# A change to a kernel

A Trainium2 kernel in raw Bass. Each change is traced through the code before it is run; then its result is given, and at the end why.

## The kernel

This version passes the check below.

~~~python
from contextlib import ExitStack
import concourse.bass as bass
from concourse import mybir
F32 = mybir.dt.float32
F32R = mybir.dt.float32r
I32 = mybir.dt.int32
U32 = mybir.dt.uint32
ALU = mybir.AluOpType
ACT = mybir.ActivationFunctionType
def bass_dlrm_tower(nc, ids, dense, tables, small_ids, small_tables, w1_pairs, w1_dense, w2, params, out):
    P = 128
    B, D = dense.shape
    NT = len(tables)
    NL = len(small_tables)
    F = NT + NL + 1
    TILES = B // P
    SLOT = 32
    NS = P // SLOT
    NQ = P // NS
    HALF = (F - 1) // 2
    KP = w1_pairs.shape[0]
    NKP = w1_pairs.shape[1]
    H1 = w1_pairs.shape[2]
    H2 = w2.shape[2]
    J1, J2 = H1 // P, H2 // P
    GF = 4
    groups = [list(range(a, min(a + GF, NT))) for a in range(0, NT, GF)]
    NG = len(groups)
    QC = 8
    NCH = NQ // QC
    QB = 4
    KR = 125
    LK = [tbl.shape[0] // KR for tbl in small_tables]
    LKMAX = max(LK)
    RAW, OH = 3, 8
    assert all(k * KR == tbl.shape[0] for k, tbl in zip(LK, small_tables))
    def onehots_before(i):
        return sum(LK[:i])
    with ExitStack() as ctx:
        def sb(name, shape, dt=F32):
            return ctx.enter_context(nc.sbuf_tensor(name, shape, dt))
        def psum(name, shape):
            return ctx.enter_context(nc.psum_tensor(name, shape, F32))
        def sem(name):
            return ctx.enter_context(nc.semaphore(name))
        ids_sb = sb("ids_sb", [P, TILES, NT], I32)
        x_sb = sb("x_sb", [P, TILES, D])
        rows = sb("rows", [P, 2, NT, D])
        small_ids_sb = sb("small_ids_sb", [P, RAW, B], I32)
        table_sb = sb("table_sb", [P, RAW, LKMAX, D])
        table_hi = sb("table_hi", [P, 2, LKMAX, D], F32R)
        table_lo = sb("table_lo", [P, 2, LKMAX, D], F32R)
        onehot = sb("onehot", [P, OH, B], F32R)
        row_no_i = sb("row_no_i", [P, len(set(LK)), LKMAX], I32)
        row_no = sb("row_no", [P, len(set(LK)), LKMAX])
        ident = sb("ident", [P, P])
        featT = sb("featT", [P, TILES, NQ, NS, SLOT])
        xT = sb("xT", [P, TILES, P])
        gram = sb("gram", [P, 2, NQ, F])
        gramT = sb("gramT", [P, 2, F + HALF, SLOT])
        pairs = sb("pairs", [P, 2, F, HALF])
        pairsT = sb("pairsT", [P, 2, NKP, P])
        w1p_sb = sb("w1p_sb", [P, NKP, H1])
        w1d_sb = sb("w1d_sb", [P, 2, H1])
        w1x = sb("w1x", [P, H1])
        w2_sb = sb("w2_sb", [P, J1, H2])
        par_sb = sb("par_sb", [P, J1 + J2 + J2])
        h1T = sb("h1T", [P, 2, J1, P])
        h2T = sb("h2T", [P, 2, J2, P])
        y_sb = sb("y_sb", [1, P, TILES])
        tr_ps = psum("tr_ps", [P, 2, GF, P])
        gram_ps = psum("gram_ps", [P, 2, 2, 512])
        mlp_ps = psum("mlp_ps", [P, 2, 512])
        ids_in, x_in, w1p_in, w1d_in, w2_in, par_in = map(sem, (
            "ids_in", "x_in", "w1p_in", "w1d_in", "w2_in", "par_in"))
        rows_in = [[sem(f"rows_in_{t}_{g}") for g in range(NG)] for t in range(TILES)]
        ident_zero, ident_ready, pad_zero = sem("ident_zero"), sem("ident_ready"), sem("pad_zero")
        w1x_ready = sem("w1x_ready")
        table_in = [sem(f"table_in_{i}") for i in range(NL)]
        small_ids_in = [sem(f"small_ids_in_{i}") for i in range(NL)]
        iota_done, row_no_ready = sem("iota_done"), sem("row_no_ready")
        hi_ready, lo_ready, onehot_made = sem("hi_ready"), sem("lo_ready"), sem("onehot_made")
        onehot_used, lookup_stored = sem("onehot_used"), sem("lookup_stored")
        tr_done = sem("tr_done")
        dense_slot, tr_stored = sem("dense_slot"), sem("tr_stored")
        gram_done = sem("gram_done")
        diag_act, diag_dve = sem("diag_act"), sem("diag_dve")
        gramT_ready, pairs_ready = sem("gramT_ready"), sem("pairs_ready")
        pairsT_done, pairsT_ready = sem("pairsT_done"), sem("pairsT_ready")
        h1_done, h1_ready = sem("h1_done"), sem("h1_ready")
        h2_done, h2_ready = sem("h2_done"), sem("h2_ready")
        y_done, y_ready, y_out = sem("y_done"), sem("y_ready"), sem("y_out")
        LAST = TILES - 1
        def h1_block(t, j):
            if t == LAST:
                return (tr_ps[:, 0, 0, :], tr_ps[:, 1, 0, :], gram_ps[:, 0, 0, 0:P], gram_ps[:, 0, 1, 0:P])[j]
            return mlp_ps[:, j % 2, (j // 2) * P:(j // 2 + 1) * P]
        def turn(t, g):
            return 1 + t * NG + g
        block = ctx.enter_context(nc.Block())
        @block.sync
        def _(sp):
            def small_table(i):
                if i >= RAW:
                    sp.wait_ge(onehot_made, onehots_before(i - RAW + 1))
                src = small_tables[i].rearrange("(p k) d -> p k d", p=KR)
                for part in (slice(0, KR // 16 * 16), slice(KR // 16 * 16, KR)):
                    sp.dma_start(table_sb[part, i % RAW, 0:LK[i], :], src[part]).then_inc(table_in[i], 16)
                every = bass.AP(small_ids.tensor, small_ids[i:i + 1, :].offset, [[0, P], [1, B]])
                sp.dma_start(small_ids_sb[:, i % RAW, :], every).then_inc(small_ids_in[i], 16)
            sp.dma_start(ids_sb[:, :, :], ids.rearrange("(p t) f -> p t f", t=TILES)).then_inc(ids_in, 16)
            small_table(0)
            sp.dma_start(x_sb[:, :, :], dense.rearrange("(p t) d -> p t d", t=TILES)).then_inc(x_in, 16)
            for i in range(1, NL):
                small_table(i)
            sp.dma_start(par_sb[:, :], params).then_inc(par_in, 16)
            sp.dma_start(w1d_sb[:, :, :], w1_dense).then_inc(w1d_in, 16)
            sp.dma_start(w1p_sb[0:KP, :, :], w1_pairs).then_inc(w1p_in, 16)
            sp.dma_start(w2_sb[:, :, :], w2).then_inc(w2_in, 16)
            sp.wait_ge(y_ready, TILES)
            sp.dma_start(out.rearrange("(a p t) o -> a p (t o)", a=1, t=TILES), y_sb[:, :, :]).then_inc(y_out, 16)
            sp.wait_ge(y_out, 16)
        @block.gpsimd
        def _(pool):
            nc.gpsimd.memset(ident[:, :], 0.0).then_inc(ident_zero, 1)
            pool.wait_ge(ident_zero, 1)
            nc.gpsimd.affine_select(out=ident[:, :], in_=ident[:, :], compare_op=ALU.not_equal, fill=1.0,
                                    base=0, pattern=[[-1, P]], channel_multiplier=1).then_inc(ident_ready, 1)
            for m, n in enumerate(sorted(set(LK))):
                last = nc.gpsimd.iota(row_no_i[:, m, :], pattern=[[1, LKMAX]], base=0, channel_multiplier=n)
            last.then_inc(iota_done, 1)
            pool.wait_ge(ids_in, 16)
            for t in range(TILES):
                for g, fs in enumerate(groups):
                    if t >= 2:
                        pool.wait_ge(tr_done, turn(t - 2, g) + 1)
                    for f in fs:
                        pool.indirect_dma_start(
                            out=rows[:, t % 2, f, :], out_offset=None, in_=tables[f][:, :],
                            in_offset=bass.IndirectOffsetOnAxis(ap=ids_sb[:, t, f:f + 1].bitcast(U32), axis=0),
                        ).then_inc(rows_in[t][g], 16)
        def store_features(copy, t, g, n):
            fs = groups[g]
            src = tr_ps[:, n % 2, 0:len(fs), :].rearrange("d f (s q) -> d f s q", s=NS)
            dst = featT[:, t, :, :, 1 + fs[0]:2 + fs[-1]].rearrange("d q s f -> d f s q")
            return copy(dst, src)
        def store_diagonal(copy, t, c, s):
            src = gram_ps[SLOT * s:SLOT * (s + 1), (t * NCH + c) % 2, :, 0:QB * NS * F]
            src = src.rearrange("p b (q r g) -> p b q r g", q=QB, r=NS)[:, :, :, s, :]
            dst = gram[SLOT * s:SLOT * (s + 1), t % 2, c * QC:(c + 1) * QC, :]
            return copy(dst.rearrange("p (b q) g -> p b q g", q=QB), src)
        @block.scalar
        def _(act):
            def features(t, g):
                n = turn(t, g)
                act.wait_ge(tr_done, n + 1)
                store_features(nc.scalar.copy, t, g, n).then_inc(tr_stored, 1)
            def diagonals(t, c):
                act.wait_ge(gram_done, t * NCH + c + 1)
                if c == 0 and t >= 2:
                    act.wait_ge(gramT_ready, t - 1)
                for s in (0, 1):
                    last = store_diagonal(nc.scalar.copy, t, c, s)
                last.then_inc(diag_act, 1)
            def hidden1(t):
                if t >= 2:
                    act.wait_ge(h2_done, J2 * (t - 1))
                for j in range(J1):
                    act.wait_ge(h1_done, t * J1 + j + 1)
                    nc.scalar.activation(h1T[:, t % 2, j, :], h1_block(t, j), ACT.Relu,
                                         bias=par_sb[:, j:j + 1]).then_inc(h1_ready, 1)
            def hidden2(t):
                if t >= 2:
                    act.wait_ge(y_done, t - 1)
                for j in range(J2):
                    act.wait_ge(h2_done, t * J2 + j + 1)
                    nc.scalar.activation(h2T[:, t % 2, j, :], mlp_ps[:, j, 0:P], ACT.Relu,
                                         bias=par_sb[:, J1 + j:J1 + j + 1]).then_inc(h2_ready, 1)
            def result(t):
                act.wait_ge(y_done, t + 1)
                nc.scalar.copy(y_sb[0:1, :, t], mlp_ps[0:1, 0, 0:P]).then_inc(y_ready, 1)
            def high_part(i):
                act.wait_ge(table_in[i], 32)
                if i >= 2:
                    act.wait_ge(onehot_used, onehots_before(i - 1))
                nc.scalar.copy(table_hi[0:KR, i % 2, 0:LK[i], :],
                               table_sb[0:KR, i % RAW, 0:LK[i], :]).then_inc(hi_ready, 1)
            def store_lookup(i):
                act.wait_ge(onehot_used, onehots_before(i + 1))
                dst = featT[:, :, :, :, 1 + NT + i].rearrange("d t q s -> d t s q")
                src = gram_ps[:, i % 2, 0, :].rearrange("d (t s q) -> d t s q", t=TILES, s=NS)
                nc.scalar.copy(dst, src).then_inc(lookup_stored, 1)
            high_part(0)
            act.wait_ge(tr_done, 1)
            act.wait_ge(dense_slot, 1)
            nc.scalar.copy(xT[:, :, :], tr_ps[:, 0, :, :]).then_inc(tr_stored, 1)
            for i in range(NL):
                if i + 1 < NL:
                    high_part(i + 1)
                store_lookup(i)
                features(i // NG, i % NG)
            for g in range(NG):
                if turn(0, g) > NL:
                    features(0, g)
            act.wait_ge(par_in, 16)
            for t in range(TILES):
                for c in range(NCH):
                    diagonals(t, c)
                    if t >= 1:
                        if c == 1:
                            hidden1(t - 1)
                        if c == 2:
                            hidden2(t - 1)
                        if c == 3:
                            result(t - 1)
                if t + 1 < TILES:
                    for g in range(NG):
                        if turn(t + 1, g) > NL:
                            features(t + 1, g)
            hidden1(LAST)
            hidden2(LAST)
            result(LAST)
        @block.vector
        def _(dve):
            def diagonals(t, c):
                dve.wait_ge(gram_done, t * NCH + c + 1)
                for s in (2, 3):
                    last = store_diagonal(nc.vector.tensor_copy, t, c, s)
                last.then_inc(diag_dve, 1)
            def arrange_pairs(t):
                dve.wait_ge(diag_dve, NCH * (t + 1))
                dve.wait_ge(diag_act, NCH * (t + 1))
                src = gram[:, t % 2, :, :].rearrange("p q g -> p g q")
                nc.vector.transpose(gramT[:, t % 2, 0:F, :], src)
                nc.vector.transpose(gramT[:, t % 2, F:F + HALF, :], src[:, 0:HALF, :]).then_inc(gramT_ready, 1)
                dve.wait_ge(gramT_ready, t + 1)
                if t >= 2:
                    dve.wait_ge(pairsT_done, t - 1)
                flat = gramT[:, t % 2, :, :].rearrange("p g f -> p (g f)")
                diag = bass.AP(flat.tensor, flat.offset + SLOT, [list(flat.ap[0]), [SLOT + 1, F], [SLOT, HALF]])
                nc.vector.tensor_copy(pairs[:, t % 2, :, :], diag).then_inc(pairs_ready, 1)
            def pairs_turned(t):
                dve.wait_ge(pairsT_done, t + 1)
                if t >= 2:
                    dve.wait_ge(h1_done, J1 * (t - 1))
                nc.vector.tensor_copy(pairsT[0:KP, t % 2, :, :],
                                      mlp_ps[0:KP, 1, 0:NKP * P].rearrange("p (c b) -> p c b", c=NKP)
                                      ).then_inc(pairsT_ready, 1)
            def low_part(i):
                dve.wait_ge(hi_ready, i + 1)
                if i >= 2:
                    dve.wait_ge(onehot_used, onehots_before(i - 1))
                nc.vector.tensor_tensor(table_lo[0:KR, i % 2, 0:LK[i], :], table_sb[0:KR, i % RAW, 0:LK[i], :],
                                        table_hi[0:KR, i % 2, 0:LK[i], :].bitcast(F32),
                                        ALU.subtract).then_inc(lo_ready, 1)
            def onehots(i):
                dve.wait_ge(small_ids_in[i], 16)
                kind = sorted(set(LK)).index(LK[i])
                for k in range(LK[i]):
                    n = onehots_before(i) + k
                    if n >= OH:
                        dve.wait_ge(onehot_used, n - OH + 1)
                    nc.vector.tensor_scalar(onehot[0:KR, n % OH, :], small_ids_sb[0:KR, i % RAW, :],
                                            row_no[0:KR, kind, k:k + 1], None,
                                            ALU.is_equal).then_inc(onehot_made, 1)
            nc.vector.memset(featT[:, :, :, :, F:SLOT], 0.0).then_inc(pad_zero, 1)
            dve.wait_ge(iota_done, 1)
            nc.vector.tensor_copy(row_no[:, :, :], row_no_i[:, :, :]).then_inc(row_no_ready, 1)
            dve.wait_ge(row_no_ready, 1)
            dve.wait_ge(tr_done, 1)
            nc.vector.tensor_copy(featT[:, :, :, :, 0].rearrange("d t q s -> d t s q"),
                                  tr_ps[:, 0, :, :].rearrange("d t (s q) -> d t s q", s=NS)).then_inc(dense_slot, 1)
            for i in range(NL):
                low_part(i)
                onehots(i)
            dve.wait_ge(w1d_in, 16)
            nc.vector.tensor_tensor(w1x[:, :], w1d_sb[:, 0, :], w1d_sb[:, 1, :], ALU.add).then_inc(w1x_ready, 1)
            for t in range(TILES):
                for c in range(NCH):
                    diagonals(t, c)
                    if t >= 1 and c == 0:
                        pairs_turned(t - 1)
                arrange_pairs(t)
            pairs_turned(LAST)
        @block.tensor
        def _(pe):
            def turn_features(t, g):
                n = turn(t, g)
                pe.wait_ge(rows_in[t][g], 16 * len(groups[g]))
                if n >= 2:
                    pe.wait_ge(tr_stored, n - 1)
                for i, f in enumerate(groups[g]):
                    last = nc.tensor.transpose(tr_ps[:, n % 2, i, :], rows[:, t % 2, f, :], ident[:, :])
                last.then_inc(tr_done, 1)
            def gram_chunk(t, c):
                m = t * NCH + c
                if m >= 2:
                    pe.wait_ge(diag_act, m - 1)
                    pe.wait_ge(diag_dve, m - 1)
                for i in range(QC):
                    q = c * QC + i
                    four = featT[:, t, q, :, :]
                    dst = gram_ps[:, m % 2, i // QB, (i % QB) * NS * F:(i % QB + 1) * NS * F]
                    last = nc.tensor.matmul(dst.rearrange("p (s f) -> p s f", s=NS),
                                            four.rearrange("d s f -> d (s f)"), four[:, :, 0:F],
                                            start=True, stop=True)
                last.then_inc(gram_done, 1)
            def turn_pairs(t):
                pe.wait_ge(pairs_ready, t + 1)
                if t >= 1:
                    pe.wait_ge(h2_ready, J2 * t)
                flat = pairs[:, t % 2, :, :].rearrange("p f k -> p (f k)")
                for c in range(NKP):
                    last = nc.tensor.transpose(mlp_ps[0:KP, 1, c * P:(c + 1) * P], flat[:, c * KP:(c + 1) * KP],
                                               ident[:, :])
                last.then_inc(pairsT_done, 1)
            def layer1_dense(t, j):
                nc.tensor.matmul(h1_block(t, j), w1x[:, j * P:(j + 1) * P], xT[:, t, :], start=True, stop=False)
            def layer1(t):
                pe.wait_ge(pairsT_ready, t + 1)
                if 1 <= t < LAST:
                    pe.wait_ge(y_ready, t)
                for j in range(J1):
                    if t < LAST:
                        if j >= 2:
                            pe.wait_ge(h1_ready, t * J1 + j - 1)
                        layer1_dense(t, j)
                    for c in range(NKP):
                        last = nc.tensor.matmul(h1_block(t, j), w1p_sb[0:KP, c, j * P:(j + 1) * P],
                                                pairsT[0:KP, t % 2, c, :], start=False, stop=(c == NKP - 1))
                    last.then_inc(h1_done, 1)
            def layer2_product(t, j, c):
                last = nc.tensor.matmul(mlp_ps[:, j, 0:P], w2_sb[:, c, j * P:(j + 1) * P],
                                        h1T[:, t % 2, c, :], start=(c == 0), stop=(c == J1 - 1))
                if c == J1 - 1:
                    last.then_inc(h2_done, 1)
            def layer2(t):
                for j in range(J2):
                    pe.wait_ge(h1_ready, t * J1 + J1 - 1 + j)
                    for c in range(J1):
                        if j == 0 and c == J1 - 1:
                            pe.wait_ge(h1_ready, (t + 1) * J1)
                        layer2_product(t, j, c)
            def layer2_last(t):
                pe.wait_ge(y_ready, t)
                for c in range(J1):
                    pe.wait_ge(h1_ready, t * J1 + c + 1)
                    for j in range(J2):
                        layer2_product(t, j, c)
            def layer3(t):
                for c in range(J2):
                    pe.wait_ge(h2_ready, t * J2 + c + 1)
                    last = nc.tensor.matmul(mlp_ps[0:1, 0, 0:P], par_sb[:, J1 + J2 + c:J1 + J2 + c + 1],
                                            h2T[:, t % 2, c, :], start=(c == 0), stop=(c == J2 - 1))
                last.then_inc(y_done, 1)
            def lookup(i):
                if i >= 2:
                    pe.wait_ge(lookup_stored, i - 1)
                pe.wait_ge(lo_ready, i + 1)
                for k in range(LK[i]):
                    n = onehots_before(i) + k
                    pe.wait_ge(onehot_made, n + 1)
                    nc.tensor.matmul(gram_ps[:, i % 2, 0, :], table_hi[0:KR, i % 2, k, :], onehot[0:KR, n % OH, :],
                                     start=(k == 0), stop=False)
                    nc.tensor.matmul(gram_ps[:, i % 2, 0, :], table_lo[0:KR, i % 2, k, :], onehot[0:KR, n % OH, :],
                                     start=False, stop=(k == LK[i] - 1)).then_inc(onehot_used, 1)
            pe.wait_ge(ident_ready, 1)
            pe.wait_ge(x_in, 16)
            for t in range(TILES):
                last = nc.tensor.transpose(tr_ps[:, 0, t, :], x_sb[:, t, :], ident[:, :])
            last.then_inc(tr_done, 1)
            for i in range(NL):
                lookup(i)
                turn_features(i // NG, i % NG)
            for g in range(NG):
                if turn(0, g) > NL:
                    turn_features(0, g)
            pe.wait_ge(pad_zero, 1)
            pe.wait_ge(lookup_stored, NL)
            pe.wait_ge(w1x_ready, 1)
            pe.wait_ge(w1p_in, 16)
            pe.wait_ge(w2_in, 16)
            pe.wait_ge(par_in, 16)
            for t in range(TILES):
                pe.wait_ge(tr_stored, turn(t, NG - 1) + 1)
                for c in range(NCH):
                    gram_chunk(t, c)
                    if t >= 1:
                        if c == 0:
                            turn_pairs(t - 1)
                        if c == 1:
                            layer1(t - 1)
                        if c == 2:
                            layer2(t - 1)
                        if c == 3:
                            layer3(t - 1)
                if t + 1 < TILES:
                    for g in range(NG):
                        if turn(t + 1, g) > NL:
                            turn_features(t + 1, g)
            pe.wait_ge(diag_act, NCH * TILES - 1)
            pe.wait_ge(diag_dve, NCH * TILES - 1)
            for j in range(J1):
                layer1_dense(LAST, j)
            turn_pairs(LAST)
            layer1(LAST)
            layer2_last(LAST)
            layer3(LAST)
def kernel(**inputs):
    import numpy as np
    import concourse.bacc as bacc
    from concourse.bass_utils import run_bass_kernel_spmd
    P = 128
    NT = 26
    SMALL = 7
    F = NT + 1
    HALF = (F - 1) // 2
    D = inputs["r_dense_features"].shape[1]
    w1 = np.asarray(inputs["W_top1"])
    H1 = w1.shape[1]
    H2 = inputs["W_top2"].shape[1]
    by_size = sorted(range(NT), key=lambda f: inputs[f"tbl_{f}"].shape[0])
    small, large = sorted(by_size[:SMALL]), sorted(by_size[SMALL:])
    slots = [0] + [1 + f for f in large + small]
    place = np.zeros((F, F), np.int64)
    iu, ju = np.triu_indices(F, k=1)
    place[iu, ju] = place[ju, iu] = D + np.arange(len(iu))
    order = np.array([place[slots[f], slots[(f + k) % F]] for f in range(F) for k in range(1, HALF + 1)])
    KP = F * HALF // 3
    w1_pairs = w1[order].reshape(3, KP, H1).transpose(1, 0, 2)
    w1_dense = np.stack([w1[0:D], w1[D + len(iu):]], axis=1)
    w2 = np.asarray(inputs["W_top2"]).reshape(-1, P, H2).transpose(1, 0, 2)
    params = np.concatenate([np.asarray(inputs[k]).reshape(-1, P).T for k in ("b_top1", "b_top2", "W_top3")], axis=1)
    ids = np.asarray(inputs["ids"])
    B = ids.shape[0]
    small_ids = ids[:, small].reshape(P, B // P, SMALL).transpose(2, 1, 0).reshape(SMALL, B)
    data = {"ids": ids[:, large], "small_ids": small_ids, "dense": inputs["r_dense_features"], "w1_pairs": w1_pairs,
            "w1_dense": w1_dense, "w2": w2, "params": params}
    data.update({f"tbl_{i}": inputs[f"tbl_{i}"] for i in range(NT)})
    nc = bacc.Bacc("TRN2", target_bir_lowering=False, num_devices=1)
    arrays, aps = {}, {}
    for name, a in data.items():
        a = np.ascontiguousarray(a)
        arrays[f"in_{name}"] = a
        aps[name] = nc.dram_tensor(f"in_{name}", a.shape, mybir.dt.from_np(a.dtype), kind="ExternalInput").ap()
    out = nc.dram_tensor("out_y", (B, 1), F32, kind="ExternalOutput").ap()
    bass_dlrm_tower(nc, aps["ids"], aps["dense"], [aps[f"tbl_{i}"] for i in large],
                    aps["small_ids"], [aps[f"tbl_{i}"] for i in small], aps["w1_pairs"], aps["w1_dense"], aps["w2"], aps["params"], out)
    r = run_bass_kernel_spmd(nc, [arrays], core_ids=[0])
    return r.results[0]["out_y"]
~~~

## The check

Each version is built for the chip and then run in the instruction-level simulator with its race detector on. The run must end, and the outputs must be finite and agree with the reference within bounds. A version can fail by a data race, a semaphore race, a deadlock, NaN or inf, wrong values, a read of memory that it has not written, or a refusal by the build. The simulator fills memory that was never written with NaN and refuses most reads of bytes that still belong to an earlier tile. The race detector takes semaphore waits and drains, with what follows from them, as order. Queue order serves between TensorE's matmuls and transposes, except in the row-tile case below; on another engine it does not order a compute instruction's write after an earlier compute instruction's read, whatever the distance. It also counts as data races, when nothing orders them, two engines on one PSUM bank and 32-partition quadrant, reads included; two matmuls from different row tiles of one tiling mode into one bank and quadrant; and two Pool instructions in which different Q7 cores both read or both write the same 16 partitions, the cores being counted from each operand's start partition. A wait on an engine's compute instruction covers its earlier compute instructions. Most reads of SBUF or PSUM bytes last written under another tensor's name are refused, padding included.

## Change 1, to the kernel above

~~~diff
--- before.py
+++ after.py
@@ -33,6 +33,7 @@
     LK = [tbl.shape[0] // KR for tbl in small_tables]
     LKMAX = max(LK)
     RAW, OH = 3, 8
+    assert LK[0] <= OH
     assert all(k * KR == tbl.shape[0] for k, tbl in zip(LK, small_tables))
     def onehots_before(i):
         return sum(LK[:i])
@@ -82,7 +83,7 @@
         hi_ready, lo_ready, onehot_made = sem("hi_ready"), sem("lo_ready"), sem("onehot_made")
         onehot_used, lookup_stored = sem("onehot_used"), sem("lookup_stored")
         tr_done = sem("tr_done")
-        dense_slot, tr_stored = sem("dense_slot"), sem("tr_stored")
+        tr_stored = sem("tr_stored")
         gram_done = sem("gram_done")
         diag_act, diag_dve = sem("diag_act"), sem("diag_dve")
         gramT_ready, pairs_ready = sem("gramT_ready"), sem("pairs_ready")
@@ -91,6 +92,7 @@
         h2_done, h2_ready = sem("h2_done"), sem("h2_ready")
         y_done, y_ready, y_out = sem("y_done"), sem("y_ready"), sem("y_out")
         LAST = TILES - 1
+        BEFORE_PAIRS = 2
         def h1_block(t, j):
             if t == LAST:
                 return (tr_ps[:, 0, 0, :], tr_ps[:, 1, 0, :], gram_ps[:, 0, 0, 0:P], gram_ps[:, 0, 1, 0:P])[j]
@@ -103,15 +105,16 @@
             def small_table(i):
                 if i >= RAW:
                     sp.wait_ge(onehot_made, onehots_before(i - RAW + 1))
+                every = bass.AP(small_ids.tensor, small_ids[i:i + 1, :].offset, [[0, P], [1, B]])
+                sp.dma_start(small_ids_sb[:, i % RAW, :], every).then_inc(small_ids_in[i], 16)
                 src = small_tables[i].rearrange("(p k) d -> p k d", p=KR)
                 for part in (slice(0, KR // 16 * 16), slice(KR // 16 * 16, KR)):
                     sp.dma_start(table_sb[part, i % RAW, 0:LK[i], :], src[part]).then_inc(table_in[i], 16)
-                every = bass.AP(small_ids.tensor, small_ids[i:i + 1, :].offset, [[0, P], [1, B]])
-                sp.dma_start(small_ids_sb[:, i % RAW, :], every).then_inc(small_ids_in[i], 16)
             sp.dma_start(ids_sb[:, :, :], ids.rearrange("(p t) f -> p t f", t=TILES)).then_inc(ids_in, 16)
             small_table(0)
+            small_table(1)
             sp.dma_start(x_sb[:, :, :], dense.rearrange("(p t) d -> p t d", t=TILES)).then_inc(x_in, 16)
-            for i in range(1, NL):
+            for i in range(2, NL):
                 small_table(i)
             sp.dma_start(par_sb[:, :], params).then_inc(par_in, 16)
             sp.dma_start(w1d_sb[:, :, :], w1_dense).then_inc(w1d_in, 16)
@@ -191,13 +194,15 @@
                 src = gram_ps[:, i % 2, 0, :].rearrange("d (t s q) -> d t s q", t=TILES, s=NS)
                 nc.scalar.copy(dst, src).then_inc(lookup_stored, 1)
             high_part(0)
-            act.wait_ge(tr_done, 1)
-            act.wait_ge(dense_slot, 1)
-            nc.scalar.copy(xT[:, :, :], tr_ps[:, 0, :, :]).then_inc(tr_stored, 1)
             for i in range(NL):
                 if i + 1 < NL:
                     high_part(i + 1)
                 store_lookup(i)
+                if i == 0:
+                    act.wait_ge(tr_done, 1)
+                    nc.scalar.copy(featT[:, :, :, :, 0].rearrange("d t q s -> d t s q"),
+                                   tr_ps[:, 0, :, :].rearrange("d t (s q) -> d t s q", s=NS))
+                    nc.scalar.copy(xT[:, :, :], tr_ps[:, 0, :, :]).then_inc(tr_stored, 1)
                 features(i // NG, i % NG)
             for g in range(NG):
                 if turn(0, g) > NL:
@@ -206,17 +211,14 @@
             for t in range(TILES):
                 for c in range(NCH):
                     diagonals(t, c)
-                    if t >= 1:
-                        if c == 1:
-                            hidden1(t - 1)
-                        if c == 2:
-                            hidden2(t - 1)
-                        if c == 3:
-                            result(t - 1)
-                if t + 1 < TILES:
-                    for g in range(NG):
-                        if turn(t + 1, g) > NL:
-                            features(t + 1, g)
+                for g in range(NG if t < LAST else 0):
+                    if turn(t + 1, g) > NL:
+                        features(t + 1, g)
+                    if g == BEFORE_PAIRS + 1:
+                        hidden1(t)
+                if t < LAST:
+                    hidden2(t)
+                    result(t)
             hidden1(LAST)
             hidden2(LAST)
             result(LAST)
@@ -267,10 +269,9 @@
             dve.wait_ge(iota_done, 1)
             nc.vector.tensor_copy(row_no[:, :, :], row_no_i[:, :, :]).then_inc(row_no_ready, 1)
             dve.wait_ge(row_no_ready, 1)
-            dve.wait_ge(tr_done, 1)
-            nc.vector.tensor_copy(featT[:, :, :, :, 0].rearrange("d t q s -> d t s q"),
-                                  tr_ps[:, 0, :, :].rearrange("d t (s q) -> d t s q", s=NS)).then_inc(dense_slot, 1)
-            for i in range(NL):
+            onehots(0)
+            low_part(0)
+            for i in range(1, NL):
                 low_part(i)
                 onehots(i)
             dve.wait_ge(w1d_in, 16)
@@ -278,10 +279,8 @@
             for t in range(TILES):
                 for c in range(NCH):
                     diagonals(t, c)
-                    if t >= 1 and c == 0:
-                        pairs_turned(t - 1)
                 arrange_pairs(t)
-            pairs_turned(LAST)
+                pairs_turned(t)
         @block.tensor
         def _(pe):
             def turn_features(t, g):
@@ -356,21 +355,29 @@
             def lookup(i):
                 if i >= 2:
                     pe.wait_ge(lookup_stored, i - 1)
+                pe.wait_ge(hi_ready, i + 1)
+                bank = gram_ps[:, i % 2, 0, :]
+                def product(part, k, n, **group):
+                    return nc.tensor.matmul(bank, part[0:KR, i % 2, k, :], onehot[0:KR, n % OH, :], **group)
+                if i == 0:
+                    for k in range(LK[0]):
+                        pe.wait_ge(onehot_made, k + 1)
+                        product(table_hi, k, k, start=(k == 0), stop=False)
                 pe.wait_ge(lo_ready, i + 1)
                 for k in range(LK[i]):
                     n = onehots_before(i) + k
-                    pe.wait_ge(onehot_made, n + 1)
-                    nc.tensor.matmul(gram_ps[:, i % 2, 0, :], table_hi[0:KR, i % 2, k, :], onehot[0:KR, n % OH, :],
-                                     start=(k == 0), stop=False)
-                    nc.tensor.matmul(gram_ps[:, i % 2, 0, :], table_lo[0:KR, i % 2, k, :], onehot[0:KR, n % OH, :],
-                                     start=False, stop=(k == LK[i] - 1)).then_inc(onehot_used, 1)
-            pe.wait_ge(ident_ready, 1)
-            pe.wait_ge(x_in, 16)
-            for t in range(TILES):
-                last = nc.tensor.transpose(tr_ps[:, 0, t, :], x_sb[:, t, :], ident[:, :])
-            last.then_inc(tr_done, 1)
+                    if i > 0:
+                        pe.wait_ge(onehot_made, n + 1)
+                        product(table_hi, k, n, start=(k == 0), stop=False)
+                    product(table_lo, k, n, start=False, stop=(k == LK[i] - 1)).then_inc(onehot_used, 1)
             for i in range(NL):
                 lookup(i)
+                if i == 0:
+                    pe.wait_ge(ident_ready, 1)
+                    pe.wait_ge(x_in, 16)
+                    for t in range(TILES):
+                        last = nc.tensor.transpose(tr_ps[:, 0, t, :], x_sb[:, t, :], ident[:, :])
+                    last.then_inc(tr_done, 1)
                 turn_features(i // NG, i % NG)
             for g in range(NG):
                 if turn(0, g) > NL:
@@ -385,19 +392,16 @@
                 pe.wait_ge(tr_stored, turn(t, NG - 1) + 1)
                 for c in range(NCH):
                     gram_chunk(t, c)
-                    if t >= 1:
-                        if c == 0:
-                            turn_pairs(t - 1)
-                        if c == 1:
-                            layer1(t - 1)
-                        if c == 2:
-                            layer2(t - 1)
-                        if c == 3:
-                            layer3(t - 1)
-                if t + 1 < TILES:
-                    for g in range(NG):
-                        if turn(t + 1, g) > NL:
-                            turn_features(t + 1, g)
+                for g in range(NG if t < LAST else 0):
+                    if turn(t + 1, g) > NL:
+                        turn_features(t + 1, g)
+                    if g == BEFORE_PAIRS:
+                        turn_pairs(t)
+                    if g == BEFORE_PAIRS + 1:
+                        layer1(t)
+                if t < LAST:
+                    layer2(t)
+                    layer3(t)
             pe.wait_ge(diag_act, NCH * TILES - 1)
             pe.wait_ge(diag_dve, NCH * TILES - 1)
             for j in range(J1):
~~~

### Trace

1. Hunks in order.
 - `assert LK[0] <= OH` is added. The size of the first small table is not printed.
 - `dense_slot` is removed.
 - `BEFORE_PAIRS = 2` is added.
 - SP: `small_table` now sends `small_ids_sb` before `table_sb`, and `small_table(1)` precedes `x_sb`.
 - ACT: the dense copy into `featT` slot 0 moves here from DVE. Both dense copies now follow `store_lookup(0)`. `hidden1`/`hidden2`/`result` move behind the chunks.
 - DVE: `onehots(0)` now precedes `low_part(0)`. The dense copy is gone, and `pairs_turned(t)` follows `arrange_pairs(t)`.
 - PE: `lookup(0)` runs all its high products, then all its low ones. The dense transposes follow it. The MLP stages sit between feature turns.
 - Shapes from the passing code: NT=19, NL=7, F=27, NG=5, NS=4, NCH=4, J2=2. The lookup bank of 512 columns is split as t, s, q, which gives TILES=4. `h1_block` has four entries, so J1=4.

2. SP slot reuse. Does the wait in `small_table` still cover all readers of the slot? The lines are `if i >= RAW: sp.wait_ge(onehot_made, onehots_before(i - RAW + 1))` and then the DMA into `table_sb[part, i % RAW, 0:LK[i], :]`.
 - With RAW=3, i=0, 1, 2 have no wait and fill slots 0, 1, 2.
 - For i=3 the wait is `onehot_made >= LK[0]`, and the destination is slot 0.
 - Slot 0 is read by `high_part(0)` on ACT and by `low_part(0)` on DVE (`table_sb[0:KR, i % RAW, ...]`).

3. What does `onehot_made = LK[0]` imply before the change? DVE ran `low_part(0)` and then `onehots(0)`. A wait on the last one-hot covered the earlier `low_part(0)`. That had waited on `hi_ready >= 1`, hence on `high_part(0)`, and that on `table_in[0] >= 32`. All users of slot 0 were therefore ordered before the refill.

4. What does it imply after the change? DVE runs `onehots(0)` and then `low_part(0)`.
 - `onehots(0)` waits on `small_ids_in[0]` and, before it, on `row_no_ready`. With n < 8 there is no `onehot_used` wait, since the assertion bounds LK[0].
 - Nothing in that prefix waits on `hi_ready` or `table_in[0]`.
 - So SP passes the wait for i=3 with order over `small_ids_sb` slot 0 only.

5. Does another wait on SP close this? Before `small_table(3)` SP only issues DMAs: ids, table 0, table 1, x, table 2. None has a wait. In `small_table(3)` the new order issues the ids DMA first and then the table DMAs, again with no wait between them. The ids DMA is safe, because its readers are the one-hots just waited for. The table DMA is not ordered after `high_part(0)` or `low_part(0)`.

6. Could the SP queue help? The DMA page of the Trainium skill says that DMAs on one queue are not ordered in their writes, and that only the completion semaphore orders them. So even the write of table 0 into slot 0 is unordered with the write of table 3 there. Both cover partitions 0 to 124 and rows up to the smaller LK, at least k=0. The ACT read and the DVE read of the same bytes are unordered with that write too. This is a data race by the check's rule, whatever the timing.

7. Tables 4 to 6. For i=4 the wait is LK[0]+LK[1]. `onehots(1)` comes after `low_part(1)`, which is after `low_part(0)`, and it waits on `hi_ready >= 2`. Slot 1 is covered. For i=5 and i=6 the order is the same, so slots 2 and 0 are covered. The fault is confined to i=3.

8. PE `lookup(0)`. It waits on `hi_ready` 1, then on `onehot_made` k+1 per product, with `start` on k=0 only. Then comes `lo_ready` 1, and the low products carry `onehot_used`. One-hot slots k < 8 are not rewritten before `onehot_used >= n-7`. All products accumulate into one `gram_ps` bank with no other group opened there in between, so the sums are whole.

9. Is there a cycle among lookup 0, ACT and DVE? `high_part(0)` needs only its DMA. DVE `low_part(0)` follows `hi_ready` 1. PE then raises `onehot_used`, and ACT reaches `store_lookup(0)` after `high_part(1)`, whose table is loaded without a wait. `tr_done` becomes 1 after `lookup(0)`, and ACT waits for it only after `store_lookup(0)`. No cycle arises.

10. Removal of `dense_slot`. Both readers of `tr_ps[:, 0]` are now on ACT, and `tr_stored` on the second copy covers the first. `turn_features(0,0)` has n=1 and uses half 1. n=2 waits on `tr_stored >= 1` before it rewrites half 0. The `featT` slot 0 bytes reach `gram_chunk` through `tr_stored >= 6`. This closes.

11. MLP schedule, t=0. Turns 6 and 7 are already done, so g=0 and g=1 do nothing.
 - At g=2 PE runs `turn_features(1,2)` and then `turn_pairs(0)`. DVE `arrange_pairs(0)` needs chunks 0 to 3, already issued, so `pairs_ready` arrives.
 - At g=3 PE runs turn 9 and then `layer1(0)`. ACT runs `features(1,3)` and then `hidden1(0)`.
 - In `layer1`, j=2 needs `h1_ready >= 1` and j=3 needs 2. ACT supplies them with no dependence on turn 10.
 - Turn 10 needs `tr_stored >= 9`, the copy of turn 8, which is earlier on ACT.

12. PSUM banks at t=0. h1 blocks alternate the two `mlp_ps` banks, and each second use of a bank waits for the ACT read. `layer2` j=0 starts on bank 0 after `h1_ready >= 3`, while block 3 is in bank 1. j=1 follows `h1_ready` 4. `layer3` in bank 0 waits on `h2_ready` 1. For a middle trip, t=2, `turn_pairs` waits on `h2_ready >= 4` and `layer1` on `y_ready >= 2`.

13. The last trip. `layer1_dense(3, j)` writes `tr_ps` and `gram_ps` buffer 0 after `diag_act` and `diag_dve` reach 15, which covers chunk 14. The `tr_ps` readers were covered by the `tr_stored` wait at t=3. `layer2_last` waits on `y_ready >= 3`. DVE `pairs_turned(3)` meets the later `turn_pairs(3)`, so no hang appears.

14. Weighing. The later schedule and the split lookup hold by the printed waits. The one fault is the refill of `table_sb` slot 0 for table 3, which `onehot_made >= LK[0]` no longer orders after the first load, `high_part(0)` and `low_part(0)`. It needs no particular value of LK beyond the assertion. The unseen LK[0] leaves a small chance that the assertion refuses the build. The forecast is that the race detector reports a data race on `table_sb`.

Verdict before the run: it fails with a data race (chance of passing: 4 in 100).

### Result

The version failed with a data race.

~~~text
RaceCondition: Single-core race (core 0)
WRITE(table_sb) without proper synchronization with prior op READ(table_sb) which is DVE instruction #11, but this WRITE is only synchronized with DVE instructions through #10. The current op is SDMA packets on HWDGE queue of SP (qSPDynamicHW) engines 0,1,2,3,4,5,6,7,8,9,10,11,12,13,14,15 (#12 on engine 0).
Prior Instruction I-538 : DVE TensorTensor wait:S[hi_ready]>=1 out=[dt.float32r@table_lo_set:[[2048, 125], [1, 1024]]] in=[dt.float32@table_sb_set:[[3072, 125], [1, 1024]], dt.float32@table_hi_set:[[2048, 125], [1, 1024]]] op=AluOpType.subtract  update:S[lo_ready]++1
Current Instruction I-65 :  SP DMACopy out=[dt.float32@table_sb_set:[[3072, 112], [1, 1024]]] in=[dt.float32@in_tbl_13_set:[[1024, 112], [1, 1024]]] queue=qSPDynamicHW mode=Copy oob_is_err=True cce_op=AluOpType.bypass single_packet=False ant_dge_precooked=True  update:S[table_in_3]+=16
~~~

## Trying a fix

Steps 4 and 5 found it: I-65 refills `table_sb` slot 0 for table 3, ordered only through DVE #10, while `low_part(0)` is DVE #11. `lo_ready >= i - RAW + 1` supplies the missing order, and through `hi_ready` covers `high_part(0)` too, keeping the early one-hots.

~~~diff
--- before.py
+++ after.py
@@ -106,4 +106,5 @@
                 if i >= RAW:
                     sp.wait_ge(onehot_made, onehots_before(i - RAW + 1))
+                    sp.wait_ge(lo_ready, i - RAW + 1)
                 every = bass.AP(small_ids.tensor, small_ids[i:i + 1, :].offset, [[0, P], [1, B]])
                 sp.dma_start(small_ids_sb[:, i % RAW, :], every).then_inc(small_ids_in[i], 16)
~~~

For i=3 SP now waits for `lo_ready >= 1`. That subtraction follows `hi_ready >= 1`, hence `high_part(0)` and both parts of `table_in[0]`, so reads and first load precede the refill. `low_part(0)` needs only table 0, already issued, so no cycle forms; x also goes out earlier. Later waits, up to `lo_ready >= 4`, repeat order already held. The remaining risk is a second fault in the moved MLP stages, whose PSUM waits appear complete. Chance of passing: 91 in 100.

The patched version passed the check.

The run confirms the diagnosis and finds no second fault in the moved MLP stages; it does not show each hunk sound alone, and the patched version was not run on a chip. The wait cures the fault and keeps the change. It orders a little more than the fault needs: the ids DMA for table 3 also waits for `lo_ready`, though its readers are already covered. Placed after that DMA, the wait would spare it. For i=4 to 6 it adds no order.

## Why change 1 failed

The deciding rule is the check's: semaphore waits, with what follows from them, give order, and a wait on an engine's compute instruction covers its earlier compute instructions but none behind it. In the passing kernel `low_part(0)` stood before `onehots(0)`, so the wait on `onehot_made` covered it. In the change `low_part(0)` stands behind those one-hots and no other wait on SP covers it, so on a chip table 3 could overwrite table 0 before it is split (not run).

The trace in hindsight. Step 4 decided it, and steps 5 and 6 closed the other ways out.

The open doubt in step 14, whether the assertion refuses the build, is settled: the build went through to the race report, so `assert LK[0] <= OH` holds. Step 7, which confines the fault to i=3, fits the code: for i=4 to 6 the one-hots waited for still follow their low parts. Steps 9 to 13 found no deadlock or second race, and the patched version, which keeps those lines, passes the check.

To carry over. When two producers on one engine are swapped, list every remote wait on the semaphore of the one that moved ahead, and check which reads and writes it used to cover by order on that engine; a buffer refill may depend on the one that moved behind it.
